# A change to a kernel

A Trainium2 kernel in raw Bass. Each change is traced through the code before it is run; then its result is given, and at the end why.

## The inputs

From the reference program:

~~~python
kernel_name = 'mk_decoder_preln_d4_seqx_r4_38baa7'
~~~

The reference program's inputs, by name, type and shape:

~~~text
x: float32 [16, 128, 256]
ctx_768: float32 [16, 128, 192]
L0_attn_Wq: float32 [256, 256]
L0_attn_bq: float32 [256]
L0_attn_Wk: float32 [256, 256]
L0_attn_bk: float32 [256]
L0_attn_Wv: float32 [256, 256]
L0_attn_bv: float32 [256]
L0_attn_Wo: float32 [256, 256]
L0_attn_bo: float32 [256]
L0_xattn_Wq: float32 [256, 256]
L0_xattn_bq: float32 [256]
L0_xattn_Wk: float32 [192, 256]
L0_xattn_bk: float32 [256]
L0_xattn_Wv: float32 [192, 256]
L0_xattn_bv: float32 [256]
L0_xattn_Wo: float32 [256, 256]
L0_xattn_bo: float32 [256]
L0_xattn_ln_gamma: float32 [256]
L0_xattn_ln_beta: float32 [256]
L0_ffn_Wr: float32 [256, 32]
L0_ffn_br: float32 [32]
L0_ffn_Wg_s: float32 [256, 128]
L0_ffn_bg_s: float32 [128]
L0_ffn_Wu_s: float32 [256, 128]
L0_ffn_bu_s: float32 [128]
L0_ffn_Wd_s: float32 [128, 256]
L0_ffn_bd_s: float32 [256]
L0_ffn_Wg: float32 [32, 256, 128]
L0_ffn_bg: float32 [32, 128]
L0_ffn_Wu: float32 [32, 256, 128]
L0_ffn_bu: float32 [32, 128]
L0_ffn_Wd: float32 [32, 128, 256]
L0_ffn_bd: float32 [32, 256]
L1_attn_W_q: float32 [256, 256]
L1_attn_W_k: float32 [256, 256]
L1_attn_W_v: float32 [256, 256]
L1_attn_W_o: float32 [256, 256]
L1_attn_centers: float32 [16, 64, 16]
L1_attn_log_scales: float32 [16, 64]
L1_attn_amplitudes: float32 [16, 64]
L1_xattn_Wq: float32 [256, 1024]
L1_xattn_Wk: float32 [192, 1024]
L1_xattn_Wv: float32 [192, 1024]
L1_xattn_Wo: float32 [1024, 256]
L1_xattn_bo: float32 [256]
L1_ffn_w_gate: float32 [1024, 256]
L1_ffn_w_up: float32 [1024, 256]
L1_ffn_w_down: float32 [256, 1024]
L2_attn_norm_w: float32 [256]
L2_attn_out_w_blk: float32 [256, 512]
L2_attn_out_b_blk: float32 [256]
L2_attn_f_in_w: float32 [1288, 256]
L2_attn_f_conv_w: float32 [768, 4]
L2_attn_f_conv_b: float32 [768]
L2_attn_f_dt_bias: float32 [8]
L2_attn_f_A_log: float32 [8]
L2_attn_f_D: float32 [8]
L2_attn_f_gnorm_w: float32 [512]
L2_attn_f_out_w: float32 [256, 512]
L2_attn_b_in_w: float32 [1288, 256]
L2_attn_b_conv_w: float32 [768, 4]
L2_attn_b_conv_b: float32 [768]
L2_attn_b_dt_bias: float32 [8]
L2_attn_b_A_log: float32 [8]
L2_attn_b_D: float32 [8]
L2_attn_b_gnorm_w: float32 [512]
L2_attn_b_out_w: float32 [256, 512]
L2_xattn_Wq: float32 [256, 512]
L2_xattn_Wk: float32 [192, 512]
L2_xattn_Wv: float32 [192, 512]
L2_xattn_Wout: float32 [512, 256]
L2_xattn_bout: float32 [256]
L2_ffn_Wg: float32 [256, 8]
L2_ffn_W1: float32 [8, 256, 512]
L2_ffn_W2: float32 [8, 512, 256]
L3_attn_proj_w: float32 [256, 256]
L3_attn_proj_b: float32 [256]
L3_attn_wq: float32 [16, 16, 16]
L3_attn_wk: float32 [16, 16, 16]
L3_xattn_Wq: float32 [256, 512]
L3_xattn_Wk: float32 [192, 512]
L3_xattn_Wv: float32 [192, 512]
L3_xattn_Wo: float32 [512, 256]
L3_xattn_bo: float32 [256]
L3_ffn_W_fc: float32 [1024, 256]
L3_ffn_b_fc: float32 [1024]
L3_ffn_A_fc: float32 [16, 256]
L3_ffn_B_fc: float32 [1024, 16]
L3_ffn_W_proj: float32 [256, 1024]
L3_ffn_b_proj: float32 [256]
L3_ffn_A_proj: float32 [16, 1024]
L3_ffn_B_proj: float32 [256, 16]
~~~

## The kernel

This version passes the check below. Parts that the changes do not touch are left out, as marked.

~~~python
from contextlib import ExitStack, contextmanager
import itertools
from itertools import count
import numpy as np
import concourse.bass as bass
from concourse import mybir
F32 = mybir.dt.float32
BF16 = mybir.dt.bfloat16
I32 = mybir.dt.int32
ALU = mybir.AluOpType
ACT = mybir.ActivationFunctionType
AX = mybir.AxisListType
P = 128
BATCH, SEQ, DIM = 16, 128, 256
KD = DIM // P
CTX = 192
GROUP = 4
GROUPS = BATCH // GROUP
GT = GROUP * SEQ
TOKENS = BATCH * SEQ
PAD = 32
# ... lines 22 to 25 left out
def sl(i, n=P):
    return slice(i * n, (i + 1) * n)
# ... lines 28 to 30 left out
        self.turn = self.count = self.names = self.due = 0
        self.side, self.coming, self.issued, self.mine = "left", [], [0, 0], 1
# ... lines 33 to 36 left out
    k.turn = 1 - k.turn
# ... lines 38 to 134 left out
    for _, _, _, engine, _ in jobs:
# ... lines 136 to 138 left out
    def bank(n):
        rows, columns = jobs[n][:2]
        return k.ps[0:rows, banks[n % B], 0:columns]
    @part.tensor
    def _(pe, s):
        for n, job in enumerate(jobs):
# ... lines 145 to 151 left out
        for n, job in enumerate(jobs):
# ... lines 153 to 158 left out
        for n, job in enumerate(jobs):
# ... lines 160 to 198 left out
def feature_jobs(dst, weights, source, rows, width, bias=None, n0=0):
# ... lines 200 to 205 left out
def token_pairs(k, source, rows, j, weights, columns, bias=None):
# ... lines 207 to 210 left out
def residual_jobs(k, g, source, tiles, weights, bias=None):
    jobs = []
    for j in range(GROUP):
        x = k.x[:, bass.ds(g * GROUP + j, 1), :]
        jobs.append((P, DIM, token_pairs(k, source, [P] * tiles, j, weights, slice(0, DIM), bias), "dve",
                     lambda nc, engine, bank, x=x: nc.vector.tensor_tensor(x, bank.rearrange("p (o d) -> p o d", o=1), x, ALU.add)))
# ... lines 217 to 220 left out
        last = nc.vector.bn_stats(k.stats[:, j, :], source(j))
    link(last)
    for j in range(GROUP):
        last = nc.vector.bn_aggr(k.moments[:, j, :], k.stats[:, j, :])
# ... lines 225 to 230 left out
def norm_part(k, g, dst, banks=(0, 1), all_tokens=None):
    nc = k.nc
    part = Part("norm", "step measured rooted normed turned")
    def source(j):
# ... lines 235 to 273 left out
def sb(k, stack, name, shape, dtype=F32):
    k.names += 1
    return stack.enter_context(k.nc.sbuf_tensor(f"{name}_{k.names}", shape, dtype, side=k.side))
# ... lines 277 to 295 left out
def l0_attn(k):
    nc = k.nc
    n = "L0_attn_"
    HEADS = 4
    with ExitStack() as stack:
# ... lines 301 to 307 left out
        side = sb(k, stack, "side", [P, 2])
# ... lines 309 to 349 left out
        for s_ in slots:
            here = list(jobs_of(s_))
# ... lines 352 to 360 left out
        with phase(k, "attention", names) as (block, s_):
# ... lines 362 to 366 left out
            def job_took(engine, job):
                by, at = taken_by[order[job]]
                engine.wait_ge(s_[f"{by}_took"], at)
            @block.tensor
            def _(pe):
# ... lines 372 to 383 left out
                def make(job):
                    kind, g, i = job
                    at = order[job]
                    if at >= 1:
                        by, done = taken_by[at - 1]
# ... lines 389 to 403 left out
                def turn(b, r):
# ... lines 405 to 428 left out
                for s in slots:
                    jobs = jobs_of(s)
                    coming, here, done = 0 <= s + 1 < BATCH, 0 <= s < BATCH, 0 <= s - 1 < BATCH
# ... lines 432 to 526 left out
            def _(act):
# ... lines 528 to 560 left out
                for s in slots:
                    jobs = jobs_of(s)
                    coming, here = 0 <= s + 1 < BATCH, 0 <= s < BATCH
# ... lines 564 to 596 left out
def cross_attention(k, layer, heads, wo_name, bo_name, kept=None, ternary_ahead=False):
    nc = k.nc
    W = heads * 64
    T = W // P
# ... lines 601 to 603 left out
    with ExitStack() as stack:
# ... lines 605 to 659 left out
        with phase(k, "cross", names) as (block, s_):
# ... lines 661 to 672 left out
            def _(pe):
# ... lines 674 to 733 left out
                def turn(n):
# ... lines 735 to 891 left out
            def _(act):
                def root(g):
                    act.wait_ge(s_["measured"], g + 1)
                    nc.scalar.activation(k.rstd[:, :], k.rstd[:, :], ACT.Sqrt).then_inc(s_["rooted"], 1)
# ... lines 896 to 974 left out
class Kept:
    JOBS = [(kind, g, i) for g in range(GROUPS) for kind in ("keys", "values") for i in range(2)]
    PIECES = 3 * len(JOBS)
    def __init__(self, k, stack, layer, ring):
        nc = k.nc
        self.k, self.layer, self.RING = k, layer, ring
        self.keys, self.values = (nc.dram_tensor(f"{layer}_{m}", (GROUPS, P, 4 * 512), F32, kind="Internal").ap().rearrange(
# ... lines 982 to 997 left out
        job, part = divmod(number, 3)
        kind, g, i = self.JOBS[job]
# ... lines 1000 to 1021 left out
        kind, g, i = self.JOBS[job]
# ... lines 1023 to 1037 left out
def l0_xattn(k):
    nc = k.nc
    n = "L0_xattn_"
    HEADS = 4
    LENGTHS, OUTER, INNER = slice(0, 2 * GROUP), slice(2 * GROUP, 3 * GROUP), slice(3 * GROUP, 4 * GROUP)
    with ExitStack() as stack:
# ... lines 1044 to 1049 left out
        side = sb(k, stack, "side", [P, 2])
# ... lines 1051 to 1060 left out
        square, root, inverse = (sb(k, stack, m, [P, 4 * GROUP]) for m in ("square", "root", "inverse"))
# ... lines 1062 to 1115 left out
        with phase(k, "attention", names) as (block, s_):
            def job_took(engine, job):
                by, at = taken_by[order[job]]
# ... lines 1119 to 1125 left out
            def _(pe):
# ... lines 1127 to 1143 left out
                def make(job):
# ... lines 1145 to 1147 left out
                    if job_before(at) is not None:
                        by, done = taken_by[job_before(at)]
# ... lines 1150 to 1170 left out
                def turn(b, r):
# ... lines 1172 to 1195 left out
                for s in slots:
                    first, second, late = jobs_of(s)
                    coming, here, done = 0 <= s + 1 < BATCH, 0 <= s < BATCH, 0 <= s - 1 < BATCH
# ... lines 1199 to 1358 left out
            def _(act):
# ... lines 1360 to 1388 left out
                for s in slots:
                    first, second, late = jobs_of(s)
                    coming, here = 0 <= s + 1 < BATCH, 0 <= s < BATCH
# ... lines 1392 to 1414 left out
            def _(pool):
# ... lines 1416 to 1445 left out
                for half in range(2):
                    g_.memset(v[half][:, :, :, :, :], 0.0).then_inc(s_["cleared"], 1)
# ... lines 1448 to 1462 left out
def l0_ffn(k):
# ... lines 1464 to 1467 left out
    SIZES = (4, 8, 4)
# ... lines 1469 to 1478 left out
    with ExitStack() as stack:
# ... lines 1480 to 1483 left out
        before = sb(k, stack, "before", [P, P])
# ... lines 1485 to 1490 left out
        rows = sb(k, stack, "rows", [P, BATCH, DIM])
        stats, moments = sb(k, stack, "stats", [P, BATCH, 6]), sb(k, stack, "moments", [P, BATCH, 2])
        rstd = sb(k, stack, "rstd", [P, BATCH])
# ... lines 1494 to 1533 left out
        JOBS = (("x", 0, 0), ("x", 0, 1), ("route", 0), ("rank", 0), ("shift", 0), ("own", 0), ("choose", 0),
# ... lines 1535 to 1542 left out
        TAKER = {"x": "act", "route": "act", "choose": "act", "rank": "dve", "shift": "dve", "own": "dve"}
# ... lines 1544 to 1572 left out
        with phase(k, "experts", names) as (block, s), ExitStack() as more:
            for r in range(4):
                s[f"wrote{r}"] = more.enter_context(nc.semaphore(f"experts_wrote{r}"))
            def job_taken(engine, job):
                by, at = taken(job)
                engine.wait_ge(s[f"{by}_took"], at)
            def job_made(engine, job):
                engine.wait_ge(s["made"], JOBS.index(job) + 1)
# ... lines 1581 to 1604 left out
            def _(pool):
# ... lines 1606 to 1623 left out
                for g in range(2):
                    for r in range(4):
                        pool.wait_ge(s[f"wrote{r}"], 16 * len(range(r, BEGIN[g] + TILES[g], 4)))
                    for t in range(FIRST[g], FIRST[g] + SIZES[g]):
                        if t >= 2:
                            pool.wait_ge(s["combined"], t - 1)
                        for c in range(TOP):
                            pool.wait_ge(s["out_taken"], gather_at(g, TOP * (t - FIRST[g]) + c))
                            nc.gpsimd.indirect_dma_start(rows[:, TOP * (t % 2) + c, :], None, back_dram[g][:, :],
                                                         bass.IndirectOffsetOnAxis(index[:, t, c:c + 1], 0)).then_inc(k.gathered[t % 2], 16)
            @block.tensor
            def _(pe):
# ... lines 1636 to 1678 left out
                def turn(m):
# ... lines 1680 to 1682 left out
                    if m % BATCHED == 0:
# ... lines 1684 to 1686 left out
                        _, values = nc.values_load_multi_w_load_instructions(
# ... lines 1688 to 1711 left out
                def turn_hidden(u):
# ... lines 1713 to 1715 left out
                    nc.tensor.transpose(hidden_bank(u), hidden[:, u % 2, :], k.ident[:, :]).then_inc(s["hidden_turned"], 1)
# ... lines 1717 to 1739 left out
            def _(act):
                def root():
                    act.wait_ge(s["measured"], 1)
                    tiles = slice(GROUP, BATCH)
                    nc.scalar.activation(rstd[:, tiles], rstd[:, tiles], ACT.Sqrt).then_inc(s["rooted"], 1)
                def take_job(job):
# ... lines 1746 to 1748 left out
                    if kind == "x":
                        out, source, function = xT[i][:, job[2], :], bank, ACT.Copy
                    elif kind == "route":
# ... lines 1752 to 1754 left out
                        source, function = bank[:, 0:E * SIZES[i]], ACT.Sigmoid
                    else:
                        if i == 0:
                            act.wait_ge(s["padded"], 1)
                        out, source, function = chosenT[i][0:E + 1, :], bank[0:E + 1, :], ACT.Copy
                    nc.scalar.activation(out, source, function).then_inc(s["act_took"], 1)
                def copy(m):
# ... lines 1762 to 1764 left out
                    nc.scalar.activation(tileT[:, m % 2, :], turned_bank(m), ACT.Copy).then_inc(s["tile_copied"], 1)
# ... lines 1766 to 1785 left out
            def _(dve):
                v = nc.vector
                link = Link(dve, s["step"])
                def norm():
# ... lines 1790 to 1799 left out
                    v.reciprocal(rstd[:, both], rstd[:, both]).then_inc(s["measured"], 1)
                    dve.wait_ge(s["rooted"], 1)
                    for t in tiles:
                        v.tensor_scalar(rows[:, t, :], k.x[:, t, :], moments[:, t, 0:1], rstd[:, t:t + 1], ALU.subtract, ALU.mult).then_inc(s["normed"], 1)
                def split_biases():
# ... lines 1805 to 1810 left out
                    for part in (1, 2):
                        source = biases if part == 1 else bias_rest
# ... lines 1813 to 1818 left out
                def mark(g):
                    T = SIZES[g]
# ... lines 1821 to 1846 left out
                def rank(g):
                    T = SIZES[g]
# ... lines 1849 to 1908 left out
                def combine(t, c):
                    if c == 0:
                        dve.wait_ge(k.gathered[t % 2], 16 * TOP * (t // 2 + 1))
# ... lines 1912 to 1941 left out
def l2_ffn(k):
# ... lines 1943 to 1952 left out
    with ExitStack() as stack:
# ... lines 1954 to 1956 left out
        same, earlier, before, inner, order = (sb(k, stack, m, [P, P]) for m in ("same", "earlier", "before", "inner", "order"))
# ... lines 1958 to 1962 left out
        rows = sb(k, stack, "rows", [P, BATCH, DIM])
        stats, moments = sb(k, stack, "stats", [P, BATCH, 6]), sb(k, stack, "moments", [P, BATCH, 2])
        rstd = sb(k, stack, "rstd", [P, BATCH])
# ... lines 1966 to 2012 left out
        with phase(k, "route", names) as (block, s), ExitStack() as more:
# ... lines 2014 to 2040 left out
            def _(pe):
# ... lines 2042 to 2066 left out
                nc.tensor.transpose(probs_bank, probs[:, :], k.ident[:, :]).then_inc(s["flipped"], 1)
# ... lines 2068 to 2076 left out
                nc.tensor.transpose(chosen_bank, tied[:, :], k.ident[:, :]).then_inc(s["sent"], 1)
# ... lines 2078 to 2086 left out
                def turn(i):
# ... lines 2088 to 2127 left out
            def _(act):
                for job in range(2):
                    kept.take(act, job, kept_banks(job), staging)
                act.wait_ge(s["measured"], 1)
                nc.scalar.activation(rstd[:, :], rstd[:, :], ACT.Sqrt).then_inc(s["rooted"], 1)
                for pair in range(BATCH // 2):
# ... lines 2134 to 2136 left out
                    nc.scalar.activation(xT[:, pair % 2, :, :, :].rearrange("p j a t -> p (j a t)"), norm_bank(pair), ACT.Copy).then_inc(s["copied"], 1)
# ... lines 2138 to 2142 left out
                nc.scalar.activation(probsT[:, :], probs_bank, ACT.Copy).then_inc(s["unflipped"], 1)
# ... lines 2144 to 2151 left out
            def _(dve):
# ... lines 2153 to 2161 left out
                v.reciprocal(rstd[:, :], rstd[:, :]).then_inc(s["measured"], 1)
                dve.wait_ge(s["rooted"], 1)
# ... lines 2164 to 2242 left out
def l3_ffn(k):
# ... lines 2244 to 2249 left out
    with ExitStack() as stack:
# ... lines 2251 to 2262 left out
        rstd = sb(k, stack, "rstd", [P, BATCH])
# ... lines 2264 to 2267 left out
        with phase(k, "feed", names) as (block, s):
# ... lines 2269 to 2276 left out
            def _(pe):
                def turn_peaks(which):
                    pe.wait_ge(s["peaked"], which + 1)
                    nc.tensor.transpose(k.ps[0:1, DOWN[0], 0:P], size[:, which, 0:1], k.ident[:, :]).then_inc(s["turned"], 1)
# ... lines 2281 to 2283 left out
                def turn(g):
# ... lines 2285 to 2352 left out
            def _(dve):
# ... lines 2354 to 2371 left out
                def measure(tiles):
# ... lines 2373 to 2380 left out
                    v.reciprocal(rstd[:, these], rstd[:, these]).then_inc(s["measured"], 1)
                def normalise(g):
                    dve.wait_ge(s["rooted"], min(g, 1) + 1)
# ... lines 2384 to 2417 left out
            def _(act):
                def root(part, tiles):
                    act.wait_ge(s["measured"], part + 1)
                    nc.scalar.activation(rstd[:, tiles], rstd[:, tiles], ACT.Sqrt).then_inc(s["rooted"], 1)
                def take_x(g):
# ... lines 2423 to 2425 left out
                    nc.scalar.activation(xT[g % 2][:, :, :].rearrange("p k t -> p (k t)"),
                                         k.ps[:, TURN[0]:TURN[1] + 1, :].rearrange("p k t -> p (k t)"), ACT.Copy).then_inc(s["x_took"], 1)
# ... lines 2428 to 2433 left out
                root(0, slice(0, GROUP))
                take_x(0)
                landed(k, act)
                for g in range(GROUPS):
                    for m in range(M):
                        gelu(g, m)
                        if g == 0 and m == 4:
                            root(1, slice(GROUP, BATCH))
                    if g + 1 < GROUPS:
                        take_x(g + 1)
def l1_attn(k):
    nc = k.nc
    H, D, C = 16, 16, 64
    PAIRS, T, R = H // 2, 2, 4
    VW, PW = D + 1, 2 * D
    n = "L1_attn_"
    yield []
    with ExitStack() as stack:
# ... lines 2452 to 2454 left out
        wo, d = weights(k, stack, n + "W_o", KD, DIM)
        centers, where = sb(k, stack, "centers", [P, T, P]), sb(k, stack, "where", [P, T, P])
        key_centers, key_where = sb(k, stack, "key_centers", [P, T, P]), sb(k, stack, "key_where", [P, T, P])
        scales, amplitude, shift = (sb(k, stack, m, [P, PAIRS]) for m in ("scales", "amplitude", "shift"))
        key_scales = sb(k, stack, "key_scales", [P, PAIRS, P])
# ... lines 2460 to 2466 stand in the diff
        TOP, LAST = 8, BATCH - GROUP
        expert_rows = sb(k, stack, "expert_rows", [P, 2, TOP, DIM])
        tables = [(centers[:, :, :], k.w[n + "centers"]), (where[:, :, :], k.w[n + "where"]), (scales[:, :], k.w[n + "log_scales"]),
                  (amplitude[:, :], k.w[n + "amplitudes"]), (key_scales[:, :, :], k.w[n + "key_scales"])]
        squares = near_q[:, 0, 0:T * P].rearrange("p (t c) -> p t c", t=T)
        rest = near_k[:, 0:2, :].rearrange("p a (b c) -> p (a b) c", b=R)
        lengths, key_lengths = k.ps[:, 0:R, 0:T], k.ps[:, 0:R, P:P + T * P].rearrange("p r (t c) -> p r t c", t=T)
        def slot_work(g):
            here, there = 0 <= g < GROUPS, 0 <= g + 1 < GROUPS
            work = []
            for i, kind in enumerate(("k", "k", "q", "q")):
                if here:
                    work.append(("round", kind, g, i % 2))
                if i == 2 and 0 <= g - 1:
# ... lines 2481 to 2490 stand in the diff
                work += [(kind, g, t) for t in range(T) for kind in ("sum", "mix")]
            return work
# ... lines 2493 to 2499 stand in the diff
        def bank(job):
            return k.ps[:, 4 + JOBS.index(job) % 4, :]
        names = "tables wq_in wk_in wv_in wo_in squared_centers summed exped_scales prepared cleared measured rooted normed squared made act_took dve_took rounds exped capped step combined"
        with phase(k, "affinity", names) as (block, s):
            def job_made(engine, job):
                engine.wait_ge(s["made"], JOBS.index(job) + 1)
            def job_taken(engine, job):
                for by in takers(job):
                    engine.wait_ge(s[f"{by}_took"], sum(by in takers(j) for j in JOBS[:JOBS.index(job) + 1]))
            def round_done(engine, name, work):
                engine.wait_ge(s[name], R * (ROUNDS.index(work) + 1))
# ... lines 2511 to 2518 left out
            def _(pe):
                def sum_squares():
                    pe.wait_ge(s["squared_centers"], 1)
                    for t in range(T):
                        for r in range(R):
                            rows = sl(r, PAD)
# ... lines 2525 to 2527 left out
                def measure(work):
# ... lines 2529 to 2533 left out
                    if kind == "k":
                        for r in range(R):
                            every = shift_parts[:, R * t + r, :].unsqueeze(1).broadcast_to([P, GROUP, P])
                            nc.tensor.matmul(k.ps[:, r, :], ones[:, :], every, start=True, stop=False)
                    for part in range(2):
                        source = ((kT, k2) if kind == "k" else (qT, q2))[part][g % 2]
                        table = ((key_centers, key_where) if kind == "k" else (centers, where))[part]
                        if kind == "q":
                            for r in range(R):
                                rows = sl(r, PAD)
                                last = nc.tensor.matmul(k.ps[:, r, :], table[rows, t, :], source[rows, t, :], start=part == 0, stop=part == 1)
                        else:
                            for j in range(GROUP):
                                for r in range(R):
                                    rows = sl(r, PAD)
                                    last = nc.tensor.matmul(k.ps[:, r, sl(j)], source[rows, t, sl(j)], table[rows, t, :], start=False,
                                                            stop=part == 1 and j == GROUP - 1)
                    last.then_inc(s["rounds"], 1)
                def make(job):
# ... lines 2553 to 2555 left out
                    if at >= 4:
                        job_taken(pe, JOBS[at - 4])
                    if kind == "x":
                        pe.wait_ge(s["normed"], g + 1)
                        for j in range(GROUP):
                            last = nc.tensor.transpose(out[:, sl(j)], k.normed[:, j, sl(i)], k.ident[:, :])
                    elif kind in "qk":
                        if g == 0 and i == 0:
                            pe.wait_ge(s[f"w{kind}_in"], 16)
                        job_taken(pe, ("x", g, KD - 1))
                        for kt in range(KD):
                            last = nc.tensor.matmul(out, (wq if kind == "q" else wk)[:, kt, sl(i)], xT[:, kt, :], start=kt == 0, stop=kt == KD - 1)
                    elif kind == "v":
                        if g == 0 and i == 0:
                            pe.wait_ge(s["wv_in"], 16)
                        for kt in range(KD):
                            last = nc.tensor.matmul(out[:, 0:DIM], xT[:, kt, sl(i)], wv[:, kt, :], start=kt == 0, stop=kt == KD - 1)
                    elif kind == "pool":
# ... lines 2574 to 2582 stand in the diff
                            pe.wait_ge(s["wo_in"], 16)
                        for t in range(T):
                            last = nc.tensor.matmul(out[:, 0:DIM], oT[:, t, sl(i)], wo[:, t, :], start=t == 0, stop=t == T - 1)
# ... lines 2586 to 2592 stand in the diff
                                last = nc.tensor.matmul(out[sl(r, PAD), sl(j)], table[:, j, R * i + r, :], near_q[:, R * i + r, sl(j)],
                                                        start=True, stop=True)
                    last.then_inc(s["made"], 1)
                for g in SLOTS:
                    for work in slot_work(g):
# ... lines 2598 to 2606 left out
            def _(act):
                def raise_round(work):
                    _, kind, g, t = work
                    act.wait_ge(s["rounds"], ROUNDS.index(work) + 1)
                    if g:
                        job_made(act, ("pool", g - 1, GROUP - 1) if kind == "k" else ("mix", g - 1, T - 1))
                    for b in range(R):
                        p = R * t + b
                        if kind == "k":
                            done = nc.scalar.activation(near_k[:, p, :], k.ps[:, b, :], ACT.Exp)
                        else:
                            done = nc.scalar.activation(near_q[:, p, :], k.ps[:, b, :], ACT.Exp, bias=shift[:, p:p + 1], scale=scales[:, p:p + 1])
                        done.then_inc(s["exped"], 1)
                def take(job):
                    kind, g, i = job
# ... lines 2622 to 2629 stand in the diff
                    nc.scalar.activation(key_scales[:, :, :], key_scales[:, :, :], ACT.Exp, scale=-2.0).then_inc(s["exped_scales"], 1)
                for g in SLOTS:
                    for work in slot_work(g):
# ... lines 2633 to 2641 stand in the diff
            @block.vector
            def _(dve):
                v = nc.vector
                link = Link(dve, s["step"])
                def prepare():
# ... lines 2647 to 2656 left out
                    for t in range(T):
                        for r in range(R):
                            rows = sl(r, PAD)
                            v.tensor_tensor(key_centers[rows, t, :], centers[rows, t, :], key_scales[rows, R * t + r, :], ALU.mult)
                            last = v.tensor_tensor(key_where[rows, t, :], where[rows, t, :], key_scales[rows, R * t + r, :], ALU.mult)
# ... lines 2662 to 2664 left out
                    for t in range(T):
                        half = slice(R * t, R * t + R)
# ... lines 2667 to 2673 left out
                def cap(work):
                    _, kind, g, t = work
                    at = ROUNDS.index(work)
                    for half in range(2):
                        dve.wait_ge(s["exped"], R * at + 2 * half + 2)
                        tile = (near_k if kind == "k" else near_q)[:, R * t + 2 * half:R * t + 2 * half + 2, :]
# ... lines 2680 to 2682 left out
                def measure(g):
# ... lines 2684 to 2689 left out
                    if g:
                        dve.wait_ge(s["rooted"], g)
                    link(v.tensor_scalar(k.rstd[:, :], k.moments[:, :, 1], LN_EPS, None, ALU.add))
                    v.reciprocal(k.rstd[:, :], k.rstd[:, :]).then_inc(s["measured"], 1)
                def norm(g):
                    dve.wait_ge(s["rooted"], g + 1)
                    if g:
                        job_made(dve, ("x", g - 1, KD - 1))
                    for j in range(GROUP):
                        last = v.tensor_scalar(k.normed[:, j, :], row(g, j), k.moments[:, j, 0:1], k.rstd[:, j:j + 1], ALU.subtract, ALU.mult)
                    last.then_inc(s["normed"], 1)
                def take(job):
                    kind, g, i = job
# ... lines 2703 to 2719 stand in the diff
                        link(v.reciprocal(share[:, i, :], share[:, i, :]))
                        last = v.tensor_tensor(oT[:, i, :], source, share[:, i, :], ALU.mult)
                    last.then_inc(s["dve_took"], 1)
                    if kind == "sum":
                        job_taken(dve, job)
                def combine(i, c):
                    t = LAST + i
                    if c == 0:
                        dve.wait_ge(k.gathered[t % 2], 16 * TOP * (t // 2 + 1))
# ... lines 2729 to 2732 left out
                        link(last)
                for g in SLOTS:
                    later = g + 2 if 0 <= g + 2 < GROUPS else None
                    steps = [] if later is None else [norm, measure]
# ... lines 2737 to 2743 stand in the diff
                            at = ROUNDS.index(work)
                            if at < 2 * GROUP:
                                for c in range(TOP // 2):
                                    combine(at // 2, at % 2 * (TOP // 2) + c)
                            if at == 2 * GROUP - 1:
                                dve.wait_ge(s["combined"], GROUP)
                        elif work[0] == "x" and work == ("x", 0, 0):
                            prepare()
                        elif "dve" in takers(work):
                            if work == ("v", 0, 0):
                                dve.wait_ge(s["cleared"], 4)
                            take(work)
# ... lines 2756 to 2762 stand in the diff
                    kind, g, i = job
                    job_taken(pool, job)
                    rows, found = (qT, q2) if kind == "q" else (kT, k2)
                    nc.gpsimd.tensor_tensor(found[g % 2][:, i, :], rows[g % 2][:, i, :], rows[g % 2][:, i, :], ALU.mult).then_inc(s["squared"], 1)
                    for last in {3: (0, 1), 6: (2,), 7: (3,)}.get(COPIES.index(job), ()):
                        if last >= 2:
                            pool.wait_ge(s["combined"], last - 1)
                        for c in range(TOP):
                            nc.gpsimd.indirect_dma_start(expert_rows[:, last % 2, c, :], None, k.last_rows[:, :],
                                                         bass.IndirectOffsetOnAxis(k.last_index[:, last, c:c + 1], 0)).then_inc(k.gathered[last % 2], 16)
def l1_ffn(k):
# ... lines 2774 to 2781 left out
    with ExitStack() as stack:
# ... lines 2783 to 2790 left out
        rows = [sb(k, stack, "rows", [P, GROUP, INNER]) for _ in range(2)]
# ... lines 2792 to 2811 left out
        def jobs_of(slot):
# ... lines 2813 to 2815 left out
            if slot == 0:
                jobs.append(("spread",))
# ... lines 2818 to 2820 left out
        JOBS = [job for slot in range(-1, GROUPS + 1) for job in jobs_of(slot)]
        TAKER = {"x": "act", "hidden": "act", "spread": "dve", "down": "dve"}
        def bank(job):
            return k.ps[:, 6 + JOBS.index(job) % 2, :]
# ... lines 2825 to 2828 left out
        names = ("late_down late_context step summed_down ternary measured rooted rounded_x made act_took dve_took "
                 "gated upped silued multiplied scaled rounded rounded_last")
        with phase(k, "ternary", names) as (block, s):
            def job_made(engine, job):
                engine.wait_ge(s["made"], JOBS.index(job) + 1)
            def job_taken(engine, job):
                by = TAKER[job[0]]
                engine.wait_ge(s[f"{by}_took"], sum(TAKER[j[0]] == by for j in JOBS[:JOBS.index(job) + 1]))
# ... lines 2837 to 2847 left out
            def _(pe):
                def context(slot):
                    if slot == 0:
                        pe.wait_ge(s["late_context"], 16 * len(kept_tables))
                    for job in kept_in(slot):
                        if job == 4 * slot:
                            first = JOBS.index(jobs_of(slot)[0])
                            for earlier in JOBS[max(0, first - 2):first]:
                                job_taken(pe, earlier)
# ... lines 2857 to 2924 left out
            def _(act):
                def root(g):
                    act.wait_ge(s["measured"], g + 1)
                    nc.scalar.activation(k.rstd[:, :], k.rstd[:, :], ACT.Sqrt).then_inc(s["rooted"], 1)
# ... lines 2929 to 2931 left out
                def take(job):
                    job_made(act, job)
                    source = bank(job).bitcast(BF16).rearrange("p (m t) -> p m t", m=2)
                    if job[0] == "x":
                        nc.scalar.activation(xTb[job[1] % 2][:, :, :], source, ACT.Copy).then_inc(s["act_took"], 1)
                    else:
# ... lines 2938 to 2940 left out
                        nc.scalar.activation(hiddenT[:, 2 * i:2 * i + 2, :], source, ACT.Copy).then_inc(s["act_took"], 1)
# ... lines 2942 to 2963 left out
            def _(dve):
# ... lines 2965 to 2974 left out
                def measure(g):
# ... lines 2976 to 2982 left out
                    v.reciprocal(k.rstd[:, :], k.rstd[:, :]).then_inc(s["measured"], 1)
# ... lines 2984 to 2988 left out
                def norm(g):
                    dve.wait_ge(s["rooted"], g + 1)
# ... lines 2991 to 3010 left out
                def scale(g):
                    here = rows[g % 2]
                    dve.wait_ge(s["multiplied"], UNITS * (g + 1))
                    inverses(here[:, :, :])
                    for j in range(GROUP):
                        last = v.tensor_scalar(here[:, j, :], here[:, j, :], inverse[:, j:j + 1], MAGIC, ALU.mult, ALU.add).then_inc(s["scaled"], 1)
                    if g == GROUPS - 1:
                        dve.wait_ge(s["scaled"], GROUP * GROUPS)
                        v.tensor_scalar(rounded[g % 2][:, :, :], here[:, :, :], MAGIC, 127.0, ALU.subtract, ALU.min).then_inc(s["rounded_last"], 1)
# ... lines 3020 to 3060 left out
def l2_attn(k):
    nc = k.nc
    INNER, STATE, HEADS, WIDTH, TAPS = 512, 128, 8, 64, 4
    M, CH = INNER // P, (INNER + 2 * STATE) // P
    COLS = 2 * INNER + 2 * STATE + HEADS
    JOBS = CH + M
# ... lines 3067 to 3069 left out
    with ExitStack() as stack:
# ... lines 3071 to 3082 left out
        select, ident = sb(k, stack, "select", [6 * HEADS, 2 * HEADS, P], BF16), sb(k, stack, "ident", [P, P], BF16)
# ... lines 3084 to 3086 left out
        with ExitStack() as inner:
# ... lines 3088 to 3105 left out
            def _(dve, s):
# ... lines 3107 to 3117 left out
                v.reciprocal(roots[:, 1, :], roots[:, 1, :]).then_inc(s["measured"], 1)
# ... lines 3119 to 3124 left out
            def _(act, s):
# ... lines 3126 to 3128 left out
                act.wait_ge(s["measured"], 1)
# ... lines 3130 to 3169 left out
        with phase(k, "scan", names) as (block, s):
# ... lines 3171 to 3175 left out
            def _(pe):
# ... lines 3177 to 3239 left out
                def turn(u, j):
# ... lines 3241 to 3315 left out
            def _(act):
# ... lines 3317 to 3329 left out
                def take_pairs(u):
                    act.wait_ge(s["paired"], u + 1)
                    need(act, "weighted", HEADS * u)
                    nc.scalar.activation(pairs[:, :, :].rearrange("p j t -> p (j t)"), k.ps[:, 5 + 9 * u % 2, :], ACT.Copy).then_inc(s["took_pairs"], 1)
# ... lines 3334 to 3347 left out
                for u in range(-2, UNITS + 1):
# ... lines 3349 to 3359 left out
                    if is_unit(u - 1):
                        act.wait_ge(s["meant"], u)
                        nc.scalar.activation(scale[(u - 1) % 2][:, :], scale[(u - 1) % 2][:, :], ACT.Sqrt).then_inc(s["scaled"], 1)
                    g = norm_in(u)
                    if g:
                        act.wait_ge(s["measured"], g)
                        nc.scalar.activation(roots[:, :, :], roots[:, :, :], ACT.Sqrt).then_inc(s["rooted"], 1)
# ... lines 3367 to 3371 left out
                    if rates_in(u) is not None:
                        act.wait_ge(s["turned_thirds"], rates_in(u) + 1)
                        nc.scalar.activation(thirdsT[:, :], k.ps[0:6 * HEADS, 7, 256:512].bitcast(BF16), ACT.Copy).then_inc(s["took_thirds"], 1)
                    if g is not None:
                        for kt in range(KD):
                            act.wait_ge(s["turned_x"], KD * g + kt + 1)
                            nc.scalar.activation(xT[g % 2][:, kt, :], k.ps[:, kt, :], ACT.Copy, scale=norm_w[:, kt:kt + 1]).then_inc(s["took_x"], 1)
# ... lines 3379 to 3408 left out
            def _(dve):
# ... lines 3410 to 3418 left out
                def tap(u, m):
                    dve.wait_ge(s["started"], CH * u + m + 1)
                    source = k.ps[:, 2 + (JOBS * u + m) % 3, :].rearrange("p (j t) -> p j t", j=GROUP)
                    out = conved[u % 2][:, m, :].rearrange("p (j t) -> p j t", j=GROUP)
                    for number in range(TAPS - 1):
                        shift = TAPS - 1 - number
                        early, shifted = slice(0, SEQ - shift), slice(shift, SEQ)
                        here, there = (shifted, early) if way(u) == "f" else (early, shifted)
# ... lines 3427 to 3431 left out
                def measure(g):
# ... lines 3433 to 3443 left out
                    v.reciprocal(roots[:, 1, :], roots[:, 1, :]).then_inc(s["measured"], 1)
# ... lines 3445 to 3501 left out
                    v.scalar_tensor_tensor(y[u % 2][:, m, :], conved[u % 2][:, m, :], small[way(u), "D"][:, m:m + 1],
                                           k.ps[:, 5 + (9 * u + 5 + m) % 2, :], ALU.mult, ALU.add).then_inc(s["skipped"], 1)
# ... lines 3504 to 3538 left out
def l3_attn(k):
    nc = k.nc
    H, D = 16, 16
    QT = TOKENS // P
# ... lines 3543 to 3545 left out
    VW = D + 1
# ... lines 3547 to 3550 left out
    with ExitStack() as stack:
# ... lines 3552 to 3558 left out
        values = sb(k, stack, "values", [P, QT, H, VW])
# ... lines 3560 to 3563 left out
        with ExitStack() as inner:
# ... lines 3565 to 3570 left out
            with phase(k, "split", names) as (block, s):
                @block.sync
                def _(sp):
# ... lines 3574 to 3582 left out
                    for turn in range(2):
                        sp.wait_ge(s[f"stored{turn}"], 16 * 3 * 2 * KD * GROUPS // 2)
# ... lines 3585 to 3587 left out
                def _(pe):
                    def turn(g):
# ... lines 3590 to 3623 left out
                def _(dve):
                    link = Link(dve, s["step"])
                    v = nc.vector
                    def normalise(g):
                        dve.wait_ge(s["rooted"], g + 1)
# ... lines 3629 to 3643 left out
                    def combine(g):
                        dve.wait_ge(k.gathered[2 + g], 16 * GROUP)
# ... lines 3646 to 3665 left out
                def _(act):
                    def root(g):
                        act.wait_ge(s["measured"], g + 1)
                        nc.scalar.activation(k.rstd[:, :], k.rstd[:, :], ACT.Sqrt).then_inc(s["rooted"], 1)
                    def take_x(g):
                        act.wait_ge(s["xturned"], g + 1)
                        nc.scalar.activation(xT[g][:, 0, :], k.ps[:, 0, :], ACT.Copy).then_inc(s["x_act"], 1)
# ... lines 3673 to 3679 left out
                    def split(g, i):
# ... lines 3681 to 3684 left out
                        nc.scalar.activation(parts[g % 2][:, 0, i, :], k.ps[:, 6 + i % 2, :], ACT.Copy).then_inc(s["first"], 1)
                    def second(g, i):
                        act.wait_ge(s["subtracted"], 2 * KD * g + i + 1)
                        nc.scalar.activation(parts[g % 2][:, 1, i, :], left[g % 2][:, i, :], ACT.Copy).then_inc(s["second"], 1)
# ... lines 3689 to 3701 left out
                def _(pool):
                    for r in range(4):
                        pool.wait_ge(k.wrote[r], 16 * len(range(r, k.tiles_back, 4)))
                    for t in range(BATCH):
                        nc.gpsimd.indirect_dma_start(expert_rows[:, t, :], None, k.expert_back[:, :],
                                                     bass.IndirectOffsetOnAxis(k.place_back[:, t:t + 1], 0)).then_inc(k.gathered[2 + t // GROUP], 16)
# ... lines 3708 to 3715 left out
        RING, SPAN, LEAD = 16, 2 * QT, 48
        SB, PB = 3, 4
        HALVES = 2 * H
        TOTAL = HALVES * SPAN
# ... lines 3720 to 3726 left out
        sums, fresh = sb(k, stack, "sums", [P, 4, 2, VW]), sb(k, stack, "fresh", [P, 4, 2, D])
        share = sb(k, stack, "share", [P, 4, 2])
        mixed_bank = k.ps[:, 7, :]
        steps = range(-LEAD, TOTAL + SPAN)
# ... lines 3731 to 3748 left out
        def bank(job):
            return k.ps[:, slot_of[job] % SB, :]
        names = ("loaded0 loaded1 loaded2 pool_step cleared fetched probed maxed peaked parted raised scored read mixed outed "
                 "unturned summed shared added value_made value_took biased")
        with phase(k, "heads", names) as (block, s):
            loaded = [s[f"loaded{i}"] for i in range(3)]
            @block.sync
            def _(sp):
                for h in range(H):
                    if h >= 3:
                        sp.wait_ge(s["scored"], 2 * SPAN * (h - 2))
                    for side, (dst, order) in enumerate(((queries[h % 3], Q_PARTS), (keys[h % 3], K_PARTS))):
                        for block_, part in enumerate(order):
                            row0 = (side * 3 + part) * DIM + h * D
                            sp.dma_start(dst[sl(block_, D), :], parts_dram[row0:row0 + D, :]).then_inc(loaded[h % 3], 16)
# ... lines 3764 to 3995 left out
        rows = sl(h % 8, 16)
# ... lines 3997 to 4011 left out
    for name, source in (("A", "A_log"), ("dt_bias", "dt_bias")):
# ... lines 4013 to 4041 left out
        k.side = ("left", "right")[i % 2]
# ... lines 4043 to 4057 left out
def build(nc, w, out):
    with ExitStack() as stack:
# ... lines 4060 to 4072 left out
        k.gathered = [stack.enter_context(nc.semaphore(f"gathered{r}")) for r in range(6)]
        k.xT = sb(k, stack, "xT", [P, KD, GT])
        k.normed = sb(k, stack, "normed", [P, GROUP, DIM])
        k.ident = sb(k, stack, "ident", [P, P])
# ... lines 4077 to 4079 left out
        k.rstd = sb(k, stack, "rstd", [P, GROUP])
# ... lines 4081 to 4115 left out
    w["side"] = np.tile(np.repeat(np.eye(2, dtype=np.float32), 16, axis=0), (4, 1))
# ... lines 4117 to 4133 left out
~~~

## The check

Each version is built for the chip and then run in the instruction-level simulator with its race detector on. The run must end, and the outputs must be finite and agree with the reference within bounds. A version can fail by a data race, a semaphore race, a deadlock, NaN or inf, wrong values, a read of memory that it has not written, or a refusal by the build. The simulator fills memory that was never written with NaN and refuses most reads of bytes that still belong to an earlier tile.

## Change 1, to the kernel above

~~~diff
--- before.py
+++ after.py
@@ -2460,7 +2460,8 @@
         shift_parts, ones = sb(k, stack, "shift_parts", [P, PAIRS, P], BF16), sb(k, stack, "ones", [P, P], BF16)
         xT = k.xT
         qT, kT, q2, k2 = ([sb(k, stack, m, [P, T, GT]) for _ in range(2)] for m in ("qT", "kT", "q2", "k2"))
-        values = [sb(k, stack, "values", [P, GROUP, H, VW]) for _ in range(2)]
+        values = [sb(k, stack, "values", [P, GROUP, H * VW + PAD - VW]) for _ in range(2)]
+        gathered = sb(k, stack, "gathered", [P, 2, 2 * P])
         near_q, near_k = (sb(k, stack, m, [P, PAIRS, GT]) for m in ("near_q", "near_k"))
         pooled, sums = sb(k, stack, "pooled", [P, GROUP, PAIRS, PW]), sb(k, stack, "sums", [P, GROUP, PAIRS, PW])
         share, oT = sb(k, stack, "share", [P, T, GT]), sb(k, stack, "oT", [P, T, GT])
@@ -2481,10 +2482,13 @@
                     work += [("project", g - 1, j) for j in range(GROUP)]
                 if there:
                     work += [[("q", g + 1, 0)], [("q", g + 1, 1)], [("k", g + 1, 0)], [("k", g + 1, 1)]][i]
-            if here:
-                work += [("pool", g, j) for j in range(GROUP)]
-            if there:
-                work += [("v", g + 1, j) for j in range(GROUP)]
+            for j in range(GROUP + 1):
+                if here and j < GROUP:
+                    work.append(("pool", g, j))
+                if there and j >= 1:
+                    work.append(("v", g + 1, j - 1))
+                if here and j >= 1:
+                    work.append(("turn", g, j - 1))
             if 0 <= g + 2 < GROUPS:
                 work += [("x", g + 2, kt) for kt in range(KD)]
             if here:
@@ -2493,7 +2497,7 @@
         SLOTS = range(-2, GROUPS + 1)
         JOBS = [w for g in SLOTS for w in slot_work(g) if w[0] != "round"]
         ROUNDS = [w for g in SLOTS for w in slot_work(g) if w[0] == "round"]
-        TAKEN_BY = {"x": ("act",), "q": ("act",), "k": ("act",)}
+        TAKEN_BY = {"x": ("act",), "q": ("act",), "k": ("act",), "pool": ("act",)}
         COPIES = [w for w in JOBS if w[0] in "qk"]
         def takers(job):
             return TAKEN_BY.get(job[0], ("dve",))
@@ -2574,9 +2578,16 @@
                         if i == 0:
                             round_done(pe, "capped", ("round", "k", g, T - 1))
                             job_taken(pe, ("v", g, GROUP - 1))
-                        for p in range(PAIRS):
-                            last = nc.tensor.matmul(out[:, sl(p, 2 * VW)], near_k[:, p, sl(i)],
-                                                    values[g % 2][:, i, sl(p, 2), :].rearrange("p h d -> p (h d)"), start=True, stop=True)
+                        for t in range(T):
+                            for side in range(2):
+                                for r in range(R):
+                                    at = (2 * (R * t + r) + side) * VW
+                                    last = nc.tensor.matmul(out[sl(r, PAD), sl(2 * t + side, C)], values[g % 2][:, i, at:at + PAD],
+                                                            near_k[:, R * t + r, P * i + C * side:P * i + C * side + C], start=True, stop=True)
+                    elif kind == "turn":
+                        job_taken(pe, ("pool", g, i))
+                        for t in range(T):
+                            last = nc.tensor.transpose(out[:, sl(t)], gathered[:, i % 2, sl(t)], k.ident[:, :])
                     elif kind == "project":
                         if i == 0:
                             job_taken(pe, ("mix", g, T - 1))
@@ -2586,7 +2597,7 @@
                     else:
                         if kind == "sum" and i == 0:
                             round_done(pe, "capped", ("round", "q", g, T - 1))
-                            job_taken(pe, ("pool", g, GROUP - 1))
+                            job_taken(pe, ("turn", g, GROUP - 1))
                         table = sums if kind == "sum" else pooled
                         for j in range(GROUP):
                             for r in range(R):
@@ -2622,8 +2633,17 @@
                     job_made(act, job)
                     if kind == "x":
                         nc.scalar.activation(xT[:, i, :], bank(job), ACT.Copy).then_inc(s["act_took"], 1)
+                    elif kind == "pool":
+                        if i >= 2:
+                            job_made(act, ("turn", g, i - 2))
+                        elif g:
+                            job_made(act, ("turn", g - 1, i + 2))
+                        nc.scalar.activation(gathered[:, i % 2, :], bank(job)[:, 0:2 * P], ACT.Copy).then_inc(s["act_took"], 1)
                     else:
                         nc.scalar.activation((qT if kind == "q" else kT)[g % 2][:, i, :], bank(job), ACT.Copy).then_inc(s["act_took"], 1)
+                def root(g):
+                    act.wait_ge(s["measured"], g + 1)
+                    nc.scalar.activation(k.rstd[:, :], k.rstd[:, :], ACT.Sqrt).then_inc(s["rooted"], 1)
                 def raise_scales():
                     act.wait_ge(s["tables"], 16 * len(tables))
                     nc.scalar.activation(scales[:, :], scales[:, :], ACT.Exp, scale=-2.0).then_inc(s["exped_scales"], 1)
@@ -2633,9 +2653,10 @@
                         if work[0] == "round":
                             raise_round(work)
                         elif "act" in takers(work):
-                            if work[0] == "x" and work[2] == 0:
-                                act.wait_ge(s["measured"], work[1] + 1)
-                                nc.scalar.activation(k.rstd[:, :], k.rstd[:, :], ACT.Sqrt).then_inc(s["rooted"], 1)
+                            if work == ("pool", g, 1) and g + 2 < GROUPS:
+                                root(g + 2)
+                            elif work[0] == "x" and work[1] < 2 and work[2] == 0:
+                                root(work[1])
                             take(work)
                         if work == ("x", 0, KD - 1):
                             raise_scales()
@@ -2703,17 +2724,17 @@
                     job_made(dve, job)
                     source = bank(job)
                     if kind == "v":
-                        last = v.tensor_copy(values[g % 2][:, i, :, 0:D], source[:, 0:DIM].rearrange("p (h d) -> p h d", d=D))
+                        last = v.tensor_copy(values[g % 2][:, i, 0:H * VW].rearrange("p (h d) -> p h d", d=VW)[:, :, 0:D],
+                                             source[:, 0:DIM].rearrange("p (h d) -> p h d", d=D))
                     elif kind == "project":
                         last = v.tensor_tensor(row(g, i), source[:, 0:DIM], row(g, i), ALU.add)
-                    elif kind == "pool":
+                    elif kind == "turn":
                         for side in range(2):
                             rows = sl(side, C)
-                            found = source[rows, 0:2 * VW * PAIRS].rearrange("p (a d) -> p a d", d=2 * VW)
+                            found = source[rows, 0:2 * P].rearrange("p (a d) -> p a d", d=PAD)
                             by = amplitude[rows, :].unsqueeze(2).broadcast_to([C, PAIRS, D])
-                            v.tensor_tensor(pooled[rows, i, :, sl(side, D)], found[:, :, VW * side:VW * side + D], by, ALU.mult)
-                            last = v.tensor_tensor(sums[rows, i, :, sl(side, D)],
-                                                   found[:, :, VW * side + D:VW * side + VW].broadcast_to([C, PAIRS, D]), by, ALU.mult)
+                            v.tensor_tensor(pooled[rows, i, :, sl(side, D)], found[:, :, 0:D], by, ALU.mult)
+                            last = v.tensor_tensor(sums[rows, i, :, sl(side, D)], found[:, :, D:VW].broadcast_to([C, PAIRS, D]), by, ALU.mult)
                     elif kind == "sum":
                         last = v.tensor_scalar(share[:, i, :], source, 1e-6, None, ALU.add)
                     else:
@@ -2737,7 +2758,7 @@
                     for work in slot_work(g):
                         if len(steps) == 2 and work[0] in ("pool", "v", "x"):
                             steps.pop()(later)
-                        if len(steps) == 1 and work[0] in ("v", "x"):
+                        if len(steps) == 1 and (work[0] == "x" or work[0] == "v" and work[2] == 1):
                             steps.pop()(later)
                         if work[0] == "round":
                             cap(work)
@@ -2756,7 +2777,7 @@
             @block.gpsimd
             def _(pool):
                 for t in range(2):
-                    nc.gpsimd.memset(values[t][:, :, :, :], 1.0).then_inc(s["cleared"], 1)
+                    nc.gpsimd.memset(values[t][:, :, :], 1.0).then_inc(s["cleared"], 1)
                 nc.gpsimd.memset(pooled[:, :, :, :], 0.0).then_inc(s["cleared"], 1)
                 nc.gpsimd.memset(sums[:, :, :, :], 0.0).then_inc(s["cleared"], 1)
                 for job in COPIES:
~~~

### Trace

1. The hunks, in order.
 - Allocation: `values` becomes flat, `[P, GROUP, H * VW + PAD - VW]`, and a two-slot SBUF buffer `gathered` `[P, 2, 256]` is added.
 - `slot_work`: pool, v and a new `turn` job are interleaved.
 - `TAKEN_BY`: pool moves to ScalarE; turn falls to VectorE.
 - PE `make`: pool has small matmuls into four quadrants, turn transposes `gathered`, and sum waits on the last turn.
 - ScalarE: takes pool into `gathered`; `root` moves to `("pool", g, 1)` for groups 2 and 3.
 - VectorE: v writes through a strided view; turn fills `pooled` and `sums`; norm's place moves to `v` with index 1.
 - GpSimd: the memset indexing is adapted.

2. Bounds of `values`. The row is 16*17 + 32 - 17 = 287 elements. `at = (2 * (R * t + r) + side) * VW` is 0 for the first head, 7*17 = 119 for t=0, r=3, side=1, and 15*17 = 255 for the last. 255+32 = 287, exactly the end. Are all 32 columns written? The memset covers `[:, :, :]` with 1.0, and v overwrites columns 17h to 17h+15. Column 17h+16 stays 1.0, and the tail 272 to 286 stays 1.0. VectorE waits `cleared` 4 before `("v", 0, 0)`, and PE pool 0 waits `job_taken(pe, ("v", g, GROUP - 1))`, so both writers are ordered before the read.

3. Pool shapes. The stationary operand is [128, 32], the moving one [128, 64], and the output is 32 rows at 32r and columns 64*(2t+side). The last one is rows 96:128, columns 192:256, so one bank holds 128 x 256. Does `start=True` by the next (t, side) in the same quadrant destroy an earlier block? The Trainium skill's PSUM page says it clears bits over the bank and quadrants, not data. Each block is a complete one-matmul group on its own columns, so nothing is lost. Row r selects column tile r, with all 128 rows as contraction; the sum matmuls use the same operand geometry.

4. Are the values the same? Before, partition c of the output held the pair p at columns 34p, and the taker used rows 64*side with columns `VW * side`. Only head 2p+side over centers 64*side to 64*side+63 was used. The new matmul computes exactly that block: near_k columns 128i + 64*side, head 2p+side. It lands at partition 32r+d, column 128t + 64*side + c. After the transpose of columns 128t, it is at partition 64*side + c, column 128t + 32r + d = 32p + d. VectorE reads `"p (a d) -> p a d", d=PAD`, a = p, with 0:16 for values and 16:17 for the sum. For p=5 (t=1, r=1) the column is 160 = 32*5. The extra rows d = 17 to 31 hold neighbouring heads or ones, hence finite sums that VectorE never reads.

5. Is `gathered` fully written before the turn reads it? ScalarE copies `bank(job)[:, 0:2 * P]`, all 128 partitions, 256 columns, all written in step 3. PE waits `job_taken(pe, ("pool", g, i))`, which counts `act_took` through that copy. WAR: the copy for i=2 waits turn (g,0) made and i=3 waits turn (g,1). For g>=1, i=0 waits turn (g-1,2) and i=1 waits turn (g-1,3). For g=0, i=0,1 there is no earlier reader. Both slots are closed.

6. Bank ring and deadlock. In slot 0, let pool0 be index a: pool0 a, pool1 a+1, v0 a+2, turn0 a+3, pool2 a+4, v1 a+5, turn1 a+6, pool3 a+7, v2 a+8, turn2 a+9, v3 a+10, turn3 a+11. PE waits the job four earlier: pool2 on pool0, pool3 on turn0, turn3 on pool3. ScalarE taking pool2 needs turn0, which PE issues before pool2 and which needs only pool0 taken. No edge goes forward. In slot 3 (no v) the order is pool0, pool1, turn0, pool2, turn1, pool3, turn2, turn3. Turn1 waits pool0 and turn3 waits turn1, so it is also backward. In slot -1 only the four v jobs appear.

7. `root` placement. Slot -2: VectorE runs measure(0) and norm(0) at x(0,0), and ScalarE runs root(0) at x(0,0). Slot -1: measure(1) at v(0,0), norm(1) at v(0,1). ScalarE has only the q and k copies before root(1) at x(1,0), and those do not need v(0,1). Slot 0: VectorE passes pool(0,0) and runs measure(2), whose `rooted` 2 has been met. ScalarE takes pool(0,0), then waits `measured` 3 at pool(0,1). VectorE takes v(1,0) and turn(0,0) and waits `rooted` 3 at v(1,1).

8. Can that last wait close a cycle? root(2) precedes ScalarE's take of pool(0,1) and needs only measure(2). VectorE before measure(2) needs the caps, whose exps ScalarE issued before the pool jobs. Turn(0,0) needs pool(0,0) taken, which precedes root. No cycle. Slot 1 repeats with `measured` 4 and `rooted` 4. Slots 2 and 3 have no root, so each group is rooted exactly once.

9. Buffers of the neighbours. norm(g+2) overwrites `k.normed` after `job_made(dve, ("x", g - 1, KD - 1))` in its own numbering, still present. For group 3, the combines and the wait `combined` GROUP happen in rounds 4 to 7, before pool(1,0) and measure(3). `xT` is overwritten by x(g+2) after PE has made it, hence after v(g+1,3), since matmuls complete in program order per the skill's TensorE page. v(g+1) writes the other `values` slot; its old reader pool(g-1) is earlier on PE.

10. `pooled` and `sums`: is turn's write ordered after mix(g-1)? VectorE waits turn(g,i) made, and PE made mix(g-1,1) in the previous slot. The read by sum waits turn(g,3) taken, and mix follows sum. near_k reuse waits `("pool", g - 1, GROUP - 1)` made, still its last reader.

11. Legality and other queues. ScalarE reads PSUM and writes SBUF in fp32; VectorE has one PSUM input per op; GpSimd touches only SBUF. `COPIES` selects kinds within "qk", and "turn" is not one, so gather indices 3, 6 and 7 are unchanged. SBUF grows by 2048 + 2*240 = 2528 bytes per partition; the total cannot be formed because other allocations are left out. PE lines 2598 to 2606 are left out too.

12. Weighing. No printed line yields a fault. The riskiest new access is the ScalarE write of `gathered[:, i % 2, :]` over a slot that an earlier transpose reads, closed by `job_made(act, ("turn", g, i - 2))` and `job_made(act, ("turn", g - 1, i + 2))`. The residual risk is space and the unseen PE loop. The forecast is that it passes.

Verdict before the run: it passes the check (chance of passing: 86 in 100).

### Result

The version passed the check. It also gave the right result on a Trainium2 chip.

## Why change 1 passed

A near version deadlocked:

~~~text
DeadlockException: Deadlock detected!
simulate(): machine quiescent with 13 timeline(s) still parked — deadlock:
  Core 0: PE waits for DVE, DVE waits for ACT, ACT waits for PE.
  Core 0: PE is stuck at I-19527 (EventSemaphore, just before kernel.py:2590): affinity6_dve_took (Sem244) is 4 and must be >= 5. DVE I-20885 (TensorCopy, kernel.py:2723) would add 1, but comes 5 instructions after I-20879, where DVE is stuck; 59 more instructions would add to it.
  Core 0: DVE is stuck at I-20879 (EventSemaphore, just before kernel.py:2716): affinity6_rooted (Sem239) is 2 and must be >= 3. ACT I-20587 (Activation, kernel.py:2655) would add 1, but comes
~~~

From that version to this one:

~~~diff
--- before.py
+++ after.py
@@ -2642,4 +2642,7 @@
                     else:
                         nc.scalar.activation((qT if kind == "q" else kT)[g % 2][:, i, :], bank(job), ACT.Copy).then_inc(s["act_took"], 1)
+                def root(g):
+                    act.wait_ge(s["measured"], g + 1)
+                    nc.scalar.activation(k.rstd[:, :], k.rstd[:, :], ACT.Sqrt).then_inc(s["rooted"], 1)
                 def raise_scales():
                     act.wait_ge(s["tables"], 16 * len(tables))
@@ -2651,7 +2654,8 @@
                             raise_round(work)
                         elif "act" in takers(work):
-                            if work[0] == "x" and work[2] == 0:
-                                act.wait_ge(s["measured"], work[1] + 1)
-                                nc.scalar.activation(k.rstd[:, :], k.rstd[:, :], ACT.Sqrt).then_inc(s["rooted"], 1)
+                            if work == ("pool", g, 1) and g + 2 < GROUPS:
+                                root(g + 2)
+                            elif work[0] == "x" and work[1] < 2 and work[2] == 0:
+                                root(work[1])
                             take(work)
                         if work == ("x", 0, KD - 1):
@@ -2755,5 +2759,5 @@
                         if len(steps) == 2 and work[0] in ("pool", "v", "x"):
                             steps.pop()(later)
-                        if len(steps) == 1 and work[0] in ("v", "x"):
+                        if len(steps) == 1 and (work[0] == "x" or work[0] == "v" and work[2] == 1):
                             steps.pop()(later)
                         if work[0] == "round":
~~~

The weak point is the ring wait on VectorE's norm. In slot 0 the jobs run pool 0, pool 1, v 0, turn 0, pool 2, v 1, turn 1. PE's `job_taken(pe, JOBS[at - 4])` therefore makes turn 1 wait for v(1,0), the fifth VectorE take.

The near version ran norm(2) before that take and rooted group 2 only at x(2,0), behind all four pool takes. Its message matches. PE has `affinity6_dve_took` at 4 and needs 5, while VectorE has `affinity6_rooted` at 2 and needs 3. The printed message ends before ScalarE's own wait. By the code it is `job_made(act, job)` for pool(0,3), the first wait of that take: PE makes pool(0,3) only after turn(0,1).

Here `if work == ("pool", g, 1) and g + 2 < GROUPS:` roots before taking pool 1. It needs only `measured` 3, which VectorE gives at pool(0,0) before any wait on later jobs. `work[0] == "v" and work[2] == 1` also moves norm(2) behind the takes of v(1,0) and turn(0,0), so turn 1 and pool 3 can be made. By trace either edit alone opens this cycle (not run).

The rule is in the code: a wait in one in-order stream must not depend on work that another stream has queued behind a wait for this stream's later work. The simulator and a chip run both passed.

The trace in hindsight. Steps 7 and 8 decide it: root(2) needs only measure(2), and norm(2) comes at v(1,1).

Step 6, "turn3 waits turn1": in slot 3 turn3 is the eighth of the run, and four earlier is pool2. Step 6, "needs only pool0 taken": turn0 also has the ring wait, on k(1,1). Step 6 never works out turn 1 in slot 0, whose wait on v(1,0) is the near version's stuck PE wait. Step 9, "happen in rounds 4 to 7": the combines span rounds 0 to 7, and the `combined` wait is at round 7. None changes the outcome.

The result settles the doubts of step 11: space, and the left-out PE lines.

To carry over. When jobs on a ring of four banks are interleaved and their takers change, list for each job the one four earlier. Then check that no taker stops before it on a signal another engine gives only after later ring jobs.
